# Eight 1000-row embedding lookups moved from indirect gathers to one-hot matmuls in float32r, with a denser feature layout and a reordered group pipeline

A Trainium2 kernel in raw Bass, reviewed for correctness before it was run.

## The reference

~~~python
import numpy as np
import jax
import jax.numpy as jnp
def _softmax(x, axis=-1):
    return jax.nn.softmax(x, axis=axis)
def _gelu(x):
    return jax.nn.gelu(x, approximate=True)
def _silu(x):
    return jax.nn.silu(x)
def _sigmoid(x):
    return jax.nn.sigmoid(x)
def _layernorm(x, axis=-1, eps=1e-05):
    m = jnp.mean(x, axis=axis, keepdims=True)
    v = jnp.var(x, axis=axis, keepdims=True)
    return (x - m) / jnp.sqrt(v + eps)
def _scatter_add(tgt, idx, src, axis=0):
    return tgt.at[idx].add(src)
def _segment_sum(src, seg, n):
    return jax.ops.segment_sum(src, seg, n)
kernel_name = 'mk_dlrm_tower_d1_rec_r8_579097'
def setup_inputs(seed: int=0):
    np.random.seed(seed)
    _w = jnp.asarray
    def _rec_inputs():
        import jax
        import jax.numpy as jnp
        _tk = jax.random.key(seed)
        ids = jnp.stack([jax.random.randint(jax.random.fold_in(_tk, 200 + f), (2048,), 0, v, jnp.int32) for f, v in enumerate([1250, 12500, 1250, 1250, 125000, 1250, 1000, 1000, 1250, 1000, 12500, 12500, 1000, 1250, 1000, 1000, 1250, 1000, 1000, 1250, 1000, 1000, 12500, 1250, 12500, 12500])], axis=1)
        tbl_0 = 0.05 * jax.random.normal(jax.random.fold_in(_tk, 500 + 0), (1250, 128), jnp.float32)
        tbl_1 = 0.05 * jax.random.normal(jax.random.fold_in(_tk, 500 + 1), (12500, 128), jnp.float32)
        tbl_2 = 0.05 * jax.random.normal(jax.random.fold_in(_tk, 500 + 2), (1250, 128), jnp.float32)
        tbl_3 = 0.05 * jax.random.normal(jax.random.fold_in(_tk, 500 + 3), (1250, 128), jnp.float32)
        tbl_4 = 0.05 * jax.random.normal(jax.random.fold_in(_tk, 500 + 4), (125000, 128), jnp.float32)
        tbl_5 = 0.05 * jax.random.normal(jax.random.fold_in(_tk, 500 + 5), (1250, 128), jnp.float32)
        tbl_6 = 0.05 * jax.random.normal(jax.random.fold_in(_tk, 500 + 6), (1000, 128), jnp.float32)
        tbl_7 = 0.05 * jax.random.normal(jax.random.fold_in(_tk, 500 + 7), (1000, 128), jnp.float32)
        tbl_8 = 0.05 * jax.random.normal(jax.random.fold_in(_tk, 500 + 8), (1250, 128), jnp.float32)
        tbl_9 = 0.05 * jax.random.normal(jax.random.fold_in(_tk, 500 + 9), (1000, 128), jnp.float32)
        tbl_10 = 0.05 * jax.random.normal(jax.random.fold_in(_tk, 500 + 10), (12500, 128), jnp.float32)
        tbl_11 = 0.05 * jax.random.normal(jax.random.fold_in(_tk, 500 + 11), (12500, 128), jnp.float32)
        tbl_12 = 0.05 * jax.random.normal(jax.random.fold_in(_tk, 500 + 12), (1000, 128), jnp.float32)
        tbl_13 = 0.05 * jax.random.normal(jax.random.fold_in(_tk, 500 + 13), (1250, 128), jnp.float32)
        tbl_14 = 0.05 * jax.random.normal(jax.random.fold_in(_tk, 500 + 14), (1000, 128), jnp.float32)
        tbl_15 = 0.05 * jax.random.normal(jax.random.fold_in(_tk, 500 + 15), (1000, 128), jnp.float32)
        tbl_16 = 0.05 * jax.random.normal(jax.random.fold_in(_tk, 500 + 16), (1250, 128), jnp.float32)
        tbl_17 = 0.05 * jax.random.normal(jax.random.fold_in(_tk, 500 + 17), (1000, 128), jnp.float32)
        tbl_18 = 0.05 * jax.random.normal(jax.random.fold_in(_tk, 500 + 18), (1000, 128), jnp.float32)
        tbl_19 = 0.05 * jax.random.normal(jax.random.fold_in(_tk, 500 + 19), (1250, 128), jnp.float32)
        tbl_20 = 0.05 * jax.random.normal(jax.random.fold_in(_tk, 500 + 20), (1000, 128), jnp.float32)
        tbl_21 = 0.05 * jax.random.normal(jax.random.fold_in(_tk, 500 + 21), (1000, 128), jnp.float32)
        tbl_22 = 0.05 * jax.random.normal(jax.random.fold_in(_tk, 500 + 22), (12500, 128), jnp.float32)
        tbl_23 = 0.05 * jax.random.normal(jax.random.fold_in(_tk, 500 + 23), (1250, 128), jnp.float32)
        tbl_24 = 0.05 * jax.random.normal(jax.random.fold_in(_tk, 500 + 24), (12500, 128), jnp.float32)
        tbl_25 = 0.05 * jax.random.normal(jax.random.fold_in(_tk, 500 + 25), (12500, 128), jnp.float32)
        _rk = jax.random.fold_in(_tk, 7)
        r_dense_features = 7.22013e-05 + 1.00017 * jax.random.normal(jax.random.fold_in(_rk, 101), (2048, 128), jnp.float32)
        W_top1 = 0.0456912 * jax.random.normal(jax.random.fold_in(_tk, 801), (479, 512), jnp.float32)
        W_top2 = 0.0441942 * jax.random.normal(jax.random.fold_in(_tk, 802), (512, 256), jnp.float32)
        W_top3 = 0.0625 * jax.random.normal(jax.random.fold_in(_tk, 803), (256, 1), jnp.float32)
        b_top1 = jnp.zeros((512,), jnp.float32)
        b_top2 = jnp.zeros((256,), jnp.float32)
        return (r_dense_features, ids, tbl_0, tbl_1, tbl_2, tbl_3, tbl_4, tbl_5, tbl_6, tbl_7, tbl_8, tbl_9, tbl_10, tbl_11, tbl_12, tbl_13, tbl_14, tbl_15, tbl_16, tbl_17, tbl_18, tbl_19, tbl_20, tbl_21, tbl_22, tbl_23, tbl_24, tbl_25, W_top1, b_top1, W_top2, b_top2, W_top3)
    r_dense_features, ids, tbl_0, tbl_1, tbl_2, tbl_3, tbl_4, tbl_5, tbl_6, tbl_7, tbl_8, tbl_9, tbl_10, tbl_11, tbl_12, tbl_13, tbl_14, tbl_15, tbl_16, tbl_17, tbl_18, tbl_19, tbl_20, tbl_21, tbl_22, tbl_23, tbl_24, tbl_25, W_top1, b_top1, W_top2, b_top2, W_top3 = _rec_inputs()
    def _L0_rec_setup():
        import jax, jax.numpy as jnp
        import numpy as np
        FEATURE_NUM = 27
        key = jax.random.key(seed)
        k1, k2 = jax.random.split(key)
        B, N, D = (8192, FEATURE_NUM - 1, 128)
        dense_features = jax.random.normal(k1, (B, D), dtype=jnp.float32)
        sparse_features = jax.random.normal(k2, (B, N, D), dtype=jnp.float32)
        return {'dense_features': dense_features, 'sparse_features': sparse_features}
    _L0_rec_all = _L0_rec_setup()
    _L0_rec_in = {k: v for k, v in _L0_rec_all.items() if k in ()}
    del _L0_rec_all
    return {'r_dense_features': r_dense_features, 'ids': ids, 'tbl_0': tbl_0, 'tbl_1': tbl_1, 'tbl_2': tbl_2, 'tbl_3': tbl_3, 'tbl_4': tbl_4, 'tbl_5': tbl_5, 'tbl_6': tbl_6, 'tbl_7': tbl_7, 'tbl_8': tbl_8, 'tbl_9': tbl_9, 'tbl_10': tbl_10, 'tbl_11': tbl_11, 'tbl_12': tbl_12, 'tbl_13': tbl_13, 'tbl_14': tbl_14, 'tbl_15': tbl_15, 'tbl_16': tbl_16, 'tbl_17': tbl_17, 'tbl_18': tbl_18, 'tbl_19': tbl_19, 'tbl_20': tbl_20, 'tbl_21': tbl_21, 'tbl_22': tbl_22, 'tbl_23': tbl_23, 'tbl_24': tbl_24, 'tbl_25': tbl_25, 'W_top1': W_top1, 'b_top1': b_top1, 'W_top2': W_top2, 'b_top2': b_top2, 'W_top3': W_top3}
def reference(r_dense_features, ids, tbl_0, tbl_1, tbl_2, tbl_3, tbl_4, tbl_5, tbl_6, tbl_7, tbl_8, tbl_9, tbl_10, tbl_11, tbl_12, tbl_13, tbl_14, tbl_15, tbl_16, tbl_17, tbl_18, tbl_19, tbl_20, tbl_21, tbl_22, tbl_23, tbl_24, tbl_25, W_top1, b_top1, W_top2, b_top2, W_top3):
    import jax
    import jax.numpy as jnp
    def _L0_rec_ref(dense_features, sparse_features):
        import jax, jax.numpy as jnp
        import numpy as np
        FEATURE_NUM = 27
        combined = jnp.concatenate([dense_features[:, None, :], sparse_features], axis=1)
        interactions = jnp.einsum('bfd,bgd->bfg', combined, combined)
        iu, ju = jnp.triu_indices(FEATURE_NUM, k=1)
        return interactions[:, iu, ju]
    e = jnp.stack([tbl_0[ids[:, 0]], tbl_1[ids[:, 1]], tbl_2[ids[:, 2]], tbl_3[ids[:, 3]], tbl_4[ids[:, 4]], tbl_5[ids[:, 5]], tbl_6[ids[:, 6]], tbl_7[ids[:, 7]], tbl_8[ids[:, 8]], tbl_9[ids[:, 9]], tbl_10[ids[:, 10]], tbl_11[ids[:, 11]], tbl_12[ids[:, 12]], tbl_13[ids[:, 13]], tbl_14[ids[:, 14]], tbl_15[ids[:, 15]], tbl_16[ids[:, 16]], tbl_17[ids[:, 17]], tbl_18[ids[:, 18]], tbl_19[ids[:, 19]], tbl_20[ids[:, 20]], tbl_21[ids[:, 21]], tbl_22[ids[:, 22]], tbl_23[ids[:, 23]], tbl_24[ids[:, 24]], tbl_25[ids[:, 25]]], axis=1)
    z = _L0_rec_ref(r_dense_features, e)
    z = z.reshape(z.shape[0], -1)
    h = jnp.concatenate([z, r_dense_features], axis=1)
    h = jnp.maximum(h @ W_top1 + b_top1, 0.0)
    h = jnp.maximum(h @ W_top2 + b_top2, 0.0)
    y = h @ W_top3
    return y
_drawn_inputs = setup_inputs
def setup_inputs(seed=0):
    import zlib
    import numpy as np
    out = dict(_drawn_inputs(seed))
    spreads = {'b_top1': (0.0, 0.1), 'b_top2': (0.0, 0.1)}
    factors = {}
    for name, (base, spread) in spreads.items():
        noise = np.random.default_rng([zlib.crc32(name.encode()), seed]).standard_normal(out[name].shape)
        drawn = base * np.exp(spread * noise) if base else spread * noise
        out[name] = jnp.asarray(drawn.astype(out[name].dtype))
    for name, factor in factors.items():
        out[name] = (out[name] * factor).astype(out[name].dtype)
    return out
~~~

## The kernel before

This version passed the check below.

~~~python
import concourse.bass as bass
from concourse import mybir
from contextlib import ExitStack
BATCH = 2048
DIM = 128
N_TABLES = 26
FEATURES = N_TABLES + 1
HIDDEN1 = 512
HIDDEN2 = 256
TILE = 128
N_TILES = BATCH // TILE
SLOTS = 2
GROUPS = N_TILES // SLOTS
GCOLS = SLOTS * TILE
PER_BANK = 512 // TILE
T_BATCHES = -(-FEATURES // PER_BANK)
ROWS = 32
PACK = 128 // ROWS
GMM = TILE // PACK
CHUNK = 8
CHUNKS = GMM // CHUNK
PAIR_G = FEATURES - 1
PAIRS = FEATURES * (FEATURES - 1) // 2
PAIR_KT = -(-PAIRS // 128)
KT1 = PAIR_KT + 1
M1 = HIDDEN1 // 128
M2 = HIDDEN2 // 128
def pair_moves():
    moves, row = [], 0
    for f in range(FEATURES - 1):
        g = f
        while g < PAIR_G:
            n = min(PAIR_G - g, 128 - row % 128)
            moves.append((f, g, n, row // 128, row % 128))
            g += n
            row += n
    return moves
MOVES = pair_moves()
def build(nc, dense, ids, tables, w1, b1, w2, b2, w3, out):
    fp32 = mybir.dt.float32
    i32 = mybir.dt.int32
    ALU = mybir.AluOpType
    ACT = mybir.ActivationFunctionType
    dense_v = dense.rearrange("(p t) d -> p t d", t=N_TILES)
    ids_v = ids.rearrange("(p t) f -> p (t f)", t=N_TILES)
    out_v = out.rearrange("(p t) o -> p (t o)", t=N_TILES)
    ctx = ExitStack()
    with ctx:
        def sb(name, shape, dt=fp32):
            return ctx.enter_context(nc.sbuf_tensor(name, shape, dt))
        def pb(name, shape):
            return ctx.enter_context(nc.psum_tensor(name, shape, fp32))
        def sem(name):
            return ctx.enter_context(nc.semaphore(name))
        ids_all = sb("ids_all", [128, N_TILES * N_TABLES], i32)
        ids_tile = sb("ids_tile", [128, SLOTS, N_TABLES], i32)
        emb = sb("emb", [128, SLOTS, N_TABLES, DIM])
        dns = sb("dns", [128, SLOTS, DIM])
        featT = [sb(f"featT{b}", [128, TILE, ROWS]) for b in range(SLOTS)]
        denseT = sb("denseT", [128, BATCH])
        gram = sb("gram", [PAIR_G, PAIR_G, GCOLS])
        pairsT = sb("pairsT", [128, PAIR_KT, GCOLS])
        h1 = sb("h1", [128, M1, GCOLS])
        h2 = sb("h2", [128, M2, GCOLS])
        y = sb("y", [128, N_TILES])
        w1_sb = sb("w1_sb", [128, KT1, HIDDEN1])
        w2_sb = sb("w2_sb", [128, M1, HIDDEN2])
        w3_sb = sb("w3_sb", [128, M2])
        b1_sb = sb("b1_sb", [128, M1])
        b2_sb = sb("b2_sb", [128, M2])
        ident = sb("ident", [128, 128])
        ps_t = [pb(f"ps_t{i}", [128, PER_BANK, TILE]) for i in range(2)]
        ps_g = [pb(f"ps_g{i}", [128, CHUNK, 128]) for i in range(2)]
        ps_m = [pb(f"ps_m{i}", [128, 512]) for i in range(2)]
        ids_loaded = sem("ids_loaded")
        ids_copied = sem("ids_copied")
        pool_passed = sem("pool_passed")
        sp_passed = sem("sp_passed")
        gathered = [sem(f"gathered{b}") for b in range(SLOTS)]
        dense_loaded = [sem(f"dense_loaded{b}") for b in range(SLOTS)]
        weights_loaded = sem("weights_loaded")
        biases_loaded = sem("biases_loaded")
        ident_ready = sem("ident_ready")
        pads_zeroed = sem("pads_zeroed")
        transposed = sem("transposed")
        feat_copied = sem("feat_copied")
        gram_made = sem("gram_made")
        gram_copied = sem("gram_copied")
        pairs_packed = sem("pairs_packed")
        h1_made = sem("h1_made")
        h1_copied = sem("h1_copied")
        h2_made = sem("h2_made")
        h2_copied = sem("h2_copied")
        y_made = sem("y_made")
        y_copied = sem("y_copied")
        out_stored = sem("out_stored")
        block = ctx.enter_context(nc.Block())
        @block.sync
        def _(sp):
            def load_dense(t, b):
                sp.dma_start(dns[:, b, :], dense_v[:, bass.ds(t, 1), :]).then_inc(dense_loaded[b], 16)
            def pack_pairs(q, first=False):
                sp.wait_ge(gram_copied, SLOTS * CHUNKS * (q + 1))
                sp.sem_inc(sp_passed)
                if not first:
                    sp.wait_ge(h1_made, M1 * q)
                    sp.sem_inc(sp_passed)
                for f, g, n, kt, row in MOVES:
                    sp.dma_start(pairsT[row:row + n, kt, :], gram[f:f + 1, g:g + n, :]).then_inc(pairs_packed, 16)
            def next_dense(q):
                for b in range(SLOTS):
                    sp.wait_ge(transposed, T_BATCHES * (SLOTS * q + b + 1))
                    sp.sem_inc(sp_passed)
                    load_dense(SLOTS * (q + 1) + b, b)
            sp.dma_start(ids_all[:, :], ids_v).then_inc(ids_loaded, 16)
            for b in range(SLOTS):
                load_dense(b, b)
            for kt in range(PAIR_KT):
                n = min(128, PAIRS - kt * 128)
                sp.dma_start(w1_sb[0:n, kt, :], w1[kt * 128:kt * 128 + n, :]).then_inc(weights_loaded, 16)
            sp.dma_start(w1_sb[:, PAIR_KT, :], w1[PAIRS:PAIRS + DIM, :]).then_inc(weights_loaded, 16)
            sp.dma_start(w2_sb[:, :, :], w2.rearrange("(k p) n -> p k n", p=128)).then_inc(weights_loaded, 16)
            next_dense(0)
            pack_pairs(0, first=True)
            with sp.Fori(1, GROUPS - 1) as q:
                next_dense(q)
                pack_pairs(q)
            pack_pairs(GROUPS - 1)
            sp.wait_ge(y_copied, GROUPS)
            sp.dma_start(out_v, y[:, :]).then_inc(out_stored, 16)
            sp.wait_ge(out_stored, 16)
        @block.gpsimd
        def _(pool):
            pool.memset(ident[:, :], 0.0).then_inc(ident_ready, 1)
            pool.wait_ge(ident_ready, 1)
            pool.affine_select(out=ident[:, :], in_=ident[:, :], compare_op=ALU.not_equal, fill=1.0,
                               base=0, pattern=[[-1, 128]], channel_multiplier=1).then_inc(ident_ready, 1)
            def gather(q, b, first=False):
                t = SLOTS * q + b
                if not first:
                    pool.wait_ge(transposed, T_BATCHES * (t - SLOTS + 1))
                    pool.sem_inc(pool_passed)
                pool.tensor_copy(ids_tile[:, b, :], ids_all[:, bass.ds(t * N_TABLES, N_TABLES)]).then_inc(ids_copied, 1)
                pool.wait_ge(ids_copied, t + 1)
                pool.sem_inc(pool_passed)
                for f in range(N_TABLES):
                    pool.indirect_dma_start(
                        out=emb[:, b, f, :], out_offset=None, in_=tables[f][:, :],
                        in_offset=bass.IndirectOffsetOnAxis(ap=ids_tile[:, b, f:f + 1], axis=0),
                    ).then_inc(gathered[b], 16)
            pool.wait_ge(ids_loaded, 16)
            for b in range(SLOTS):
                gather(0, b, first=True)
            with pool.Fori(1, GROUPS) as q:
                for b in range(SLOTS):
                    gather(q, b)
        @block.tensor
        def _(pe):
            def transposes(q, b, first=False):
                pe.wait_ge(gathered[b], 16 * N_TABLES * (q + 1))
                pe.wait_ge(dense_loaded[b], 16 * (q + 1))
                for i in range(T_BATCHES):
                    n = b * T_BATCHES + i
                    if not (first and n < 2):
                        pe.wait_ge(feat_copied, SLOTS * T_BATCHES * q + n - 1)
                    for k in range(min(PER_BANK, FEATURES - i * PER_BANK)):
                        f = i * PER_BANK + k
                        src = dns[:, b, :] if f == 0 else emb[:, b, f - 1, :]
                        last = nc.tensor.transpose(ps_t[n % 2][:, k, :], src, ident[:, :])
                    last.then_inc(transposed, 1)
            def gram_products(q, b, first=False):
                pe.wait_ge(feat_copied, T_BATCHES * (SLOTS * q + b + 1))
                for c in range(CHUNKS):
                    n = b * CHUNKS + c
                    if not (first and n < 2):
                        pe.wait_ge(gram_copied, SLOTS * CHUNKS * q + n - 1)
                    for k in range(CHUNK):
                        s = (c * CHUNK + k) * PACK
                        last = nc.tensor.matmul(ps_g[n % 2][:, k, 0:PACK * PAIR_G], featT[b][:, s:s + PACK, :],
                                                featT[b][:, s:s + PACK, 1:FEATURES], start=True, stop=True)
                    last.then_inc(gram_made, 1)
            def layer1(q, first=False):
                pe.wait_ge(pairs_packed, 16 * len(MOVES) * (q + 1))
                for m in range(M1):
                    if m >= 2:
                        pe.wait_ge(h1_copied, M1 * q + m - 1)
                    elif not first and m == 0:
                        pe.wait_ge(y_copied, q)
                    elif not first and m == 1:
                        pe.wait_ge(h2_copied, M2 * q)
                    for kt in range(KT1):
                        n = min(128, PAIRS - kt * 128) if kt < PAIR_KT else 128
                        rhs = pairsT[0:n, kt, :] if kt < PAIR_KT else denseT[:, bass.ds(q * GCOLS, GCOLS)]
                        last = nc.tensor.matmul(ps_m[m % 2][:, 0:GCOLS], w1_sb[0:n, kt, m * 128:(m + 1) * 128], rhs,
                                                start=(kt == 0), stop=(kt == KT1 - 1))
                    last.then_inc(h1_made, 1)
            def layers23(q):
                for m in range(M2):
                    pe.wait_ge(h1_copied, M1 * (q + 1))
                    for kt in range(M1):
                        last = nc.tensor.matmul(ps_m[m % 2][:, 0:GCOLS], w2_sb[:, kt, m * 128:(m + 1) * 128],
                                                h1[:, kt, :], start=(kt == 0), stop=(kt == M1 - 1))
                    last.then_inc(h2_made, 1)
                pe.wait_ge(h2_copied, M2 * (q + 1))
                for b in range(SLOTS):
                    for kt in range(M2):
                        last = nc.tensor.matmul(ps_m[0][:, b:b + 1], h2[:, kt, b * TILE:(b + 1) * TILE],
                                                w3_sb[:, kt:kt + 1], start=(kt == 0), stop=(kt == M2 - 1))
                last.then_inc(y_made, 1)
            pe.wait_ge(ident_ready, 2)
            pe.wait_ge(pads_zeroed, SLOTS)
            for b in range(SLOTS):
                transposes(0, b, first=True)
                gram_products(0, b, first=True)
            pe.wait_ge(weights_loaded, 16 * (KT1 + 1))
            pe.wait_ge(biases_loaded, 48)
            transposes(1, 0)
            gram_products(1, 0)
            layer1(0, first=True)
            transposes(1, 1)
            gram_products(1, 1)
            layers23(0)
            with pe.Fori(2, GROUPS) as q:
                transposes(q, 0)
                gram_products(q, 0)
                layer1(q - 1)
                transposes(q, 1)
                gram_products(q, 1)
                layers23(q - 1)
            layer1(GROUPS - 1)
            layers23(GROUPS - 1)
        @block.vector
        def _(dve):
            for b in range(SLOTS):
                nc.vector.memset(featT[b][:, :, FEATURES:ROWS], 0.0).then_inc(pads_zeroed, 1)
            def copy_features(q, b, first=False):
                if not first:
                    dve.wait_ge(gram_made, CHUNKS * (SLOTS * (q - 1) + b + 1))
                for i in range(T_BATCHES):
                    n = b * T_BATCHES + i
                    dve.wait_ge(transposed, SLOTS * T_BATCHES * q + n + 1)
                    k = min(PER_BANK, FEATURES - i * PER_BANK)
                    if i == 0:
                        nc.vector.tensor_copy(denseT[:, bass.ds(q * GCOLS + b * TILE, TILE)], ps_t[n % 2][:, 0, :])
                    nc.vector.tensor_copy(
                        featT[b][:, :, i * PER_BANK:i * PER_BANK + k].rearrange("d s f -> d f s"),
                        ps_t[n % 2][:, 0:k, :]).then_inc(feat_copied, 1)
            for b in range(SLOTS):
                copy_features(0, b, first=True)
            with dve.Fori(1, GROUPS) as q:
                for b in range(SLOTS):
                    copy_features(q, b)
        @block.scalar
        def _(act):
            with nc.allow_non_contiguous_dma(reason="768 bias values, once"):
                act.dma_start(b1_sb[:, :], b1.rearrange("(m p) -> p m", p=128)).then_inc(biases_loaded, 16)
                act.dma_start(b2_sb[:, :], b2.rearrange("(m p) -> p m", p=128)).then_inc(biases_loaded, 16)
                act.dma_start(w3_sb[:, :], w3.rearrange("(m p) o -> p (m o)", p=128)).then_inc(biases_loaded, 16)
            def copy_gram(q, b, first=False):
                if b == 0 and not first:
                    act.wait_ge(pairs_packed, 16 * len(MOVES) * q)
                for c in range(CHUNKS):
                    n = b * CHUNKS + c
                    act.wait_ge(gram_made, SLOTS * CHUNKS * q + n + 1)
                    cols = gram[:, :, b * TILE + c * CHUNK * PACK:b * TILE + (c + 1) * CHUNK * PACK]
                    cols = cols.rearrange("f g (k s) -> f s k g", s=PACK)
                    for s in range(PACK):
                        last = nc.scalar.activation(
                            cols[:, s, :, :], ps_g[n % 2][s * ROWS:s * ROWS + PAIR_G, :, s * PAIR_G:(s + 1) * PAIR_G],
                            ACT.Copy)
                    last.then_inc(gram_copied, 1)
            def relu1(q):
                for m in range(M1):
                    act.wait_ge(h1_made, M1 * q + m + 1)
                    nc.scalar.activation(h1[:, m, :], ps_m[m % 2][:, 0:GCOLS], ACT.Relu,
                                         bias=b1_sb[:, m:m + 1]).then_inc(h1_copied, 1)
            def relu2(q):
                for m in range(M2):
                    act.wait_ge(h2_made, M2 * q + m + 1)
                    nc.scalar.activation(h2[:, m, :], ps_m[m % 2][:, 0:GCOLS], ACT.Relu,
                                         bias=b2_sb[:, m:m + 1]).then_inc(h2_copied, 1)
                act.wait_ge(y_made, q + 1)
                nc.scalar.activation(y[:, bass.ds(q * SLOTS, SLOTS)], ps_m[0][:, 0:SLOTS], ACT.Copy).then_inc(y_copied, 1)
            for b in range(SLOTS):
                copy_gram(0, b, first=True)
            act.wait_ge(biases_loaded, 48)
            with act.Fori(1, GROUPS) as q:
                copy_gram(q, 0)
                relu1(q - 1)
                copy_gram(q, 1)
                relu2(q - 1)
            relu1(GROUPS - 1)
            relu2(GROUPS - 1)
def kernel(**inputs):
    import numpy as _np
    import concourse.bacc as _bacc
    from concourse import mybir as _mybir
    from concourse.bass_utils import run_bass_kernel_spmd as _run
    nc = _bacc.Bacc("TRN2", target_bir_lowering=False, num_devices=1)
    names = ["r_dense_features", "ids"] + [f"tbl_{f}" for f in range(N_TABLES)]
    names += ["W_top1", "b_top1", "W_top2", "b_top2", "W_top3"]
    arrays, args = {}, {}
    for name in names:
        a = _np.ascontiguousarray(inputs[name])
        arrays[f"in_{name}_dram"] = a
        args[name] = nc.dram_tensor(f"in_{name}_dram", a.shape, _mybir.dt.from_np(a.dtype), kind="ExternalInput").ap()
    out = nc.dram_tensor("out_0_dram", (BATCH, 1), _mybir.dt.float32, kind="ExternalOutput").ap()
    build(nc, args["r_dense_features"], args["ids"], [args[f"tbl_{f}"] for f in range(N_TABLES)], args["W_top1"],
          args["b_top1"], args["W_top2"], args["b_top2"], args["W_top3"], out)
    r = _run(nc, [arrays], core_ids=[0])
    return r.results[0]["out_0_dram"]
~~~

## The change

The change cuts the indirect gathers per tile from 26 to 18. Eight of the 1000-row tables stay in SBUF, split into a float32r high part and a float32r remainder, and their rows are selected by one-hot matmuls that write already transposed features. The ids are spread over partitions by a matmul against an identity and compared with a row number per partition. The host permutes the id columns and the W_top1 rows to match the new feature order. `featT` is packed at 27 columns per sample, and the tensor, vector and scalar streams are reordered so that the id spreading and the MLP share `ps_m`.

~~~diff
--- before.py
+++ after.py
@@ -2,19 +2,34 @@
 from concourse import mybir
 from contextlib import ExitStack
 BATCH = 2048
 DIM = 128
-N_TABLES = 26
+TABLE_ROWS = [1250, 12500, 1250, 1250, 125000, 1250, 1000, 1000, 1250, 1000, 12500, 12500, 1000,
+              1250, 1000, 1000, 1250, 1000, 1000, 1250, 1000, 1000, 12500, 1250, 12500, 12500]
+N_TABLES = len(TABLE_ROWS)
 FEATURES = N_TABLES + 1
 HIDDEN1 = 512
 HIDDEN2 = 256
 TILE = 128
 N_TILES = BATCH // TILE
 SLOTS = 2
 GROUPS = N_TILES // SLOTS
 GCOLS = SLOTS * TILE
+N_ONEHOT = 8
+SMALL = min(TABLE_ROWS)
+ONEHOT_TABLES = [f for f in range(N_TABLES) if TABLE_ROWS[f] == SMALL][:N_ONEHOT]
+GATHERED_TABLES = [f for f in range(N_TABLES) if f not in ONEHOT_TABLES]
+N_GATHERED = len(GATHERED_TABLES)
+TABLE_ORDER = GATHERED_TABLES + ONEHOT_TABLES
+SPLIT = N_GATHERED + 1
+OH_ROWS = 8
+OH_PARTS = SMALL // OH_ROWS
+OH_PER_BANK = 512 // GCOLS
+OH_BANKS = N_ONEHOT // OH_PER_BANK
+STAGES = 6
 PER_BANK = 512 // TILE
-T_BATCHES = -(-FEATURES // PER_BANK)
+T_BATCHES = -(-SPLIT // PER_BANK)
+T_USES = OH_BANKS + SLOTS * T_BATCHES
 ROWS = 32
 PACK = 128 // ROWS
 GMM = TILE // PACK
 CHUNK = 8
@@ -35,10 +50,20 @@
             g += n
             row += n
     return moves
 MOVES = pair_moves()
+def w1_rows():
+    place = [0] + [f + 1 for f in TABLE_ORDER]
+    start = [f * (2 * FEATURES - f - 1) // 2 for f in range(FEATURES)]
+    rows = []
+    for i in range(FEATURES):
+        for j in range(i + 1, FEATURES):
+            f, g = sorted((place[i], place[j]))
+            rows.append(start[f] + g - f - 1)
+    return rows + list(range(PAIRS, PAIRS + DIM))
 def build(nc, dense, ids, tables, w1, b1, w2, b2, w3, out):
     fp32 = mybir.dt.float32
+    fp32r = mybir.dt.float32r
     i32 = mybir.dt.int32
     ALU = mybir.AluOpType
     ACT = mybir.ActivationFunctionType
     dense_v = dense.rearrange("(p t) d -> p t d", t=N_TILES)
@@ -52,14 +77,22 @@
             return ctx.enter_context(nc.psum_tensor(name, shape, fp32))
         def sem(name):
             return ctx.enter_context(nc.semaphore(name))
         ids_all = sb("ids_all", [128, N_TILES * N_TABLES], i32)
-        ids_tile = sb("ids_tile", [128, SLOTS, N_TABLES], i32)
-        emb = sb("emb", [128, SLOTS, N_TABLES, DIM])
+        ids_tile = sb("ids_tile", [128, SLOTS, N_GATHERED], i32)
+        ids_cast = sb("ids_cast", [128, SLOTS, N_ONEHOT], fp32r)
+        emb = sb("emb", [128, SLOTS, N_GATHERED, DIM])
         dns = sb("dns", [128, SLOTS, DIM])
-        featT = [sb(f"featT{b}", [128, TILE, ROWS]) for b in range(SLOTS)]
+        featT = sb("featT", [128, SLOTS, TILE * FEATURES + ROWS - FEATURES])
         denseT = sb("denseT", [128, BATCH])
-        gram = sb("gram", [PAIR_G, PAIR_G, GCOLS])
+        gram_all = sb("gram", [128, PAIR_G * GCOLS])
+        gram = gram_all[0:PAIR_G, :].rearrange("f (g n) -> f g n", g=PAIR_G)
+        stage = gram_all[0:OH_PARTS, 0:STAGES * OH_ROWS * DIM].rearrange("p (i n) -> p i n", i=STAGES)
+        table_high = sb("table_high", [OH_PARTS, N_ONEHOT, OH_ROWS * DIM], fp32r)
+        table_low = sb("table_low", [OH_PARTS, N_ONEHOT, OH_ROWS * DIM], fp32r)
+        row_id_int = sb("row_id_int", [128, OH_ROWS], i32)
+        row_id = sb("row_id", [128, OH_ROWS])
+        onehot = sb("onehot", [128, 2, OH_ROWS, GCOLS], fp32r)
         pairsT = sb("pairsT", [128, PAIR_KT, GCOLS])
         h1 = sb("h1", [128, M1, GCOLS])
         h2 = sb("h2", [128, M2, GCOLS])
         y = sb("y", [128, N_TILES])
@@ -68,9 +101,10 @@
         w3_sb = sb("w3_sb", [128, M2])
         b1_sb = sb("b1_sb", [128, M1])
         b2_sb = sb("b2_sb", [128, M2])
         ident = sb("ident", [128, 128])
-        ps_t = [pb(f"ps_t{i}", [128, PER_BANK, TILE]) for i in range(2)]
+        ident_r = sb("ident_r", [128, 128], fp32r)
+        ps_t = [pb(f"ps_t{i}", [128, PER_BANK * TILE]) for i in range(2)]
         ps_g = [pb(f"ps_g{i}", [128, CHUNK, 128]) for i in range(2)]
         ps_m = [pb(f"ps_m{i}", [128, 512]) for i in range(2)]
         ids_loaded = sem("ids_loaded")
         ids_copied = sem("ids_copied")
@@ -81,8 +115,17 @@
         weights_loaded = sem("weights_loaded")
         biases_loaded = sem("biases_loaded")
         ident_ready = sem("ident_ready")
         pads_zeroed = sem("pads_zeroed")
+        row_ids_made = sem("row_ids_made")
+        setup_done = sem("setup_done")
+        stage_loaded = [sem(f"stage_loaded{i}") for i in range(N_ONEHOT)]
+        high_made = sem("high_made")
+        low_made = sem("low_made")
+        ids_casted = sem("ids_casted")
+        ids_spread = sem("ids_spread")
+        onehot_made = sem("onehot_made")
+        onehot_used = sem("onehot_used")
         transposed = sem("transposed")
         feat_copied = sem("feat_copied")
         gram_made = sem("gram_made")
         gram_copied = sem("gram_copied")
@@ -111,11 +154,19 @@
                 for b in range(SLOTS):
                     sp.wait_ge(transposed, T_BATCHES * (SLOTS * q + b + 1))
                     sp.sem_inc(sp_passed)
                     load_dense(SLOTS * (q + 1) + b, b)
+            def load_table(i):
+                sp.dma_start(stage[:, i % STAGES, :], tables[ONEHOT_TABLES[i]].rearrange(
+                    "(p k) d -> p (k d)", k=OH_ROWS)).then_inc(stage_loaded[i], 16)
             sp.dma_start(ids_all[:, :], ids_v).then_inc(ids_loaded, 16)
             for b in range(SLOTS):
                 load_dense(b, b)
+            for i in range(N_ONEHOT):
+                if i >= STAGES:
+                    sp.wait_ge(high_made, i - STAGES + 1)
+                    sp.wait_ge(low_made, i - STAGES + 1)
+                load_table(i)
             for kt in range(PAIR_KT):
                 n = min(128, PAIRS - kt * 128)
                 sp.dma_start(w1_sb[0:n, kt, :], w1[kt * 128:kt * 128 + n, :]).then_inc(weights_loaded, 16)
             sp.dma_start(w1_sb[:, PAIR_KT, :], w1[PAIRS:PAIRS + DIM, :]).then_inc(weights_loaded, 16)
@@ -134,19 +185,20 @@
             pool.memset(ident[:, :], 0.0).then_inc(ident_ready, 1)
             pool.wait_ge(ident_ready, 1)
             pool.affine_select(out=ident[:, :], in_=ident[:, :], compare_op=ALU.not_equal, fill=1.0,
                                base=0, pattern=[[-1, 128]], channel_multiplier=1).then_inc(ident_ready, 1)
+            pool.iota(row_id_int[:, :], pattern=[[1, OH_ROWS]], base=0, channel_multiplier=OH_ROWS).then_inc(row_ids_made, 1)
             def gather(q, b, first=False):
                 t = SLOTS * q + b
                 if not first:
                     pool.wait_ge(transposed, T_BATCHES * (t - SLOTS + 1))
                     pool.sem_inc(pool_passed)
-                pool.tensor_copy(ids_tile[:, b, :], ids_all[:, bass.ds(t * N_TABLES, N_TABLES)]).then_inc(ids_copied, 1)
+                pool.tensor_copy(ids_tile[:, b, :], ids_all[:, bass.ds(t * N_TABLES, N_GATHERED)]).then_inc(ids_copied, 1)
                 pool.wait_ge(ids_copied, t + 1)
                 pool.sem_inc(pool_passed)
-                for f in range(N_TABLES):
+                for f in range(N_GATHERED):
                     pool.indirect_dma_start(
-                        out=emb[:, b, f, :], out_offset=None, in_=tables[f][:, :],
+                        out=emb[:, b, f, :], out_offset=None, in_=tables[GATHERED_TABLES[f]][:, :],
                         in_offset=bass.IndirectOffsetOnAxis(ap=ids_tile[:, b, f:f + 1], axis=0),
                     ).then_inc(gathered[b], 16)
             pool.wait_ge(ids_loaded, 16)
             for b in range(SLOTS):
@@ -155,40 +207,65 @@
                 for b in range(SLOTS):
                     gather(q, b)
         @block.tensor
         def _(pe):
-            def transposes(q, b, first=False):
-                pe.wait_ge(gathered[b], 16 * N_TABLES * (q + 1))
+            def spread_ids(i):
+                for b in range(SLOTS):
+                    last = nc.tensor.matmul(ps_m[i % 2][:, b * TILE:(b + 1) * TILE],
+                                            ids_cast[:, b, i:i + 1].to_broadcast([128, 128]), ident_r[:, :],
+                                            start=True, stop=True)
+                last.then_inc(ids_spread, 1)
+            def spread_first_ids(q):
+                pe.wait_ge(ids_casted, q + 1)
+                for i in range(2):
+                    spread_ids(i)
+            def onehot_products(q, first=False):
+                for i in range(N_ONEHOT):
+                    j, k = i // OH_PER_BANK, i % OH_PER_BANK
+                    pe.wait_ge(onehot_made, N_ONEHOT * q + i + 1)
+                    if first:
+                        pe.wait_ge(high_made, i + 1)
+                        pe.wait_ge(low_made, i + 1)
+                    if k == 0 and not (first and j < 2):
+                        pe.wait_ge(feat_copied, T_USES * q + j - 1)
+                    for r in range(OH_ROWS):
+                        for part in (table_high, table_low):
+                            last = nc.tensor.matmul(
+                                ps_t[j % 2][:, k * GCOLS:(k + 1) * GCOLS], part[:, i, r * DIM:(r + 1) * DIM],
+                                onehot[0:OH_PARTS, i % 2, r, :], start=(r == 0 and part is table_high),
+                                stop=(r == OH_ROWS - 1 and part is table_low))
+                    last.then_inc(onehot_used, 1)
+                    if i + 2 < N_ONEHOT:
+                        spread_ids(i + 2)
+            def transposes(q, b):
+                pe.wait_ge(gathered[b], 16 * N_GATHERED * (q + 1))
                 pe.wait_ge(dense_loaded[b], 16 * (q + 1))
                 for i in range(T_BATCHES):
-                    n = b * T_BATCHES + i
-                    if not (first and n < 2):
-                        pe.wait_ge(feat_copied, SLOTS * T_BATCHES * q + n - 1)
-                    for k in range(min(PER_BANK, FEATURES - i * PER_BANK)):
+                    n = OH_BANKS + b * T_BATCHES + i
+                    pe.wait_ge(feat_copied, T_USES * q + n - 1)
+                    for k in range(min(PER_BANK, SPLIT - i * PER_BANK)):
                         f = i * PER_BANK + k
                         src = dns[:, b, :] if f == 0 else emb[:, b, f - 1, :]
-                        last = nc.tensor.transpose(ps_t[n % 2][:, k, :], src, ident[:, :])
+                        last = nc.tensor.transpose(ps_t[n % 2][:, k * TILE:(k + 1) * TILE], src, ident[:, :])
                     last.then_inc(transposed, 1)
             def gram_products(q, b, first=False):
-                pe.wait_ge(feat_copied, T_BATCHES * (SLOTS * q + b + 1))
+                pe.wait_ge(feat_copied, T_USES * q + OH_BANKS + T_BATCHES * (b + 1))
                 for c in range(CHUNKS):
                     n = b * CHUNKS + c
                     if not (first and n < 2):
                         pe.wait_ge(gram_copied, SLOTS * CHUNKS * q + n - 1)
                     for k in range(CHUNK):
                         s = (c * CHUNK + k) * PACK
-                        last = nc.tensor.matmul(ps_g[n % 2][:, k, 0:PACK * PAIR_G], featT[b][:, s:s + PACK, :],
-                                                featT[b][:, s:s + PACK, 1:FEATURES], start=True, stop=True)
+                        samples = featT[:, b, s * FEATURES:(s + PACK) * FEATURES].rearrange("d (s f) -> d s f", s=PACK)
+                        padded = bass.AP(featT, featT[:, b, s * FEATURES:].offset, [featT[:, b, :].ap[0], [FEATURES, PACK], [1, ROWS]])
+                        last = nc.tensor.matmul(ps_g[n % 2][:, k, 0:PACK * PAIR_G], padded, samples[:, :, 1:FEATURES],
+                                                start=True, stop=True)
                     last.then_inc(gram_made, 1)
-            def layer1(q, first=False):
+            def layer1(q):
                 pe.wait_ge(pairs_packed, 16 * len(MOVES) * (q + 1))
                 for m in range(M1):
                     if m >= 2:
                         pe.wait_ge(h1_copied, M1 * q + m - 1)
-                    elif not first and m == 0:
-                        pe.wait_ge(y_copied, q)
-                    elif not first and m == 1:
-                        pe.wait_ge(h2_copied, M2 * q)
                     for kt in range(KT1):
                         n = min(128, PAIRS - kt * 128) if kt < PAIR_KT else 128
                         rhs = pairsT[0:n, kt, :] if kt < PAIR_KT else denseT[:, bass.ds(q * GCOLS, GCOLS)]
                         last = nc.tensor.matmul(ps_m[m % 2][:, 0:GCOLS], w1_sb[0:n, kt, m * 128:(m + 1) * 128], rhs,
@@ -206,57 +283,106 @@
                     for kt in range(M2):
                         last = nc.tensor.matmul(ps_m[0][:, b:b + 1], h2[:, kt, b * TILE:(b + 1) * TILE],
                                                 w3_sb[:, kt:kt + 1], start=(kt == 0), stop=(kt == M2 - 1))
                 last.then_inc(y_made, 1)
-            pe.wait_ge(ident_ready, 2)
-            pe.wait_ge(pads_zeroed, SLOTS)
-            for b in range(SLOTS):
-                transposes(0, b, first=True)
-                gram_products(0, b, first=True)
+                pe.wait_ge(y_copied, q + 1)
+            pe.wait_ge(setup_done, 3)
+            spread_first_ids(0)
+            onehot_products(0, first=True)
+            transposes(0, 0)
+            gram_products(0, 0, first=True)
+            spread_first_ids(1)
+            transposes(0, 1)
+            gram_products(0, 1)
             pe.wait_ge(weights_loaded, 16 * (KT1 + 1))
-            pe.wait_ge(biases_loaded, 48)
-            transposes(1, 0)
-            gram_products(1, 0)
-            layer1(0, first=True)
-            transposes(1, 1)
-            gram_products(1, 1)
-            layers23(0)
-            with pe.Fori(2, GROUPS) as q:
+            with pe.Fori(1, GROUPS - 1) as q:
+                onehot_products(q)
                 transposes(q, 0)
                 gram_products(q, 0)
                 layer1(q - 1)
+                layers23(q - 1)
+                spread_first_ids(q + 1)
                 transposes(q, 1)
                 gram_products(q, 1)
-                layers23(q - 1)
+            onehot_products(GROUPS - 1)
+            transposes(GROUPS - 1, 0)
+            gram_products(GROUPS - 1, 0)
+            layer1(GROUPS - 2)
+            layers23(GROUPS - 2)
+            transposes(GROUPS - 1, 1)
+            gram_products(GROUPS - 1, 1)
             layer1(GROUPS - 1)
             layers23(GROUPS - 1)
         @block.vector
         def _(dve):
-            for b in range(SLOTS):
-                nc.vector.memset(featT[b][:, :, FEATURES:ROWS], 0.0).then_inc(pads_zeroed, 1)
-            def copy_features(q, b, first=False):
+            def cast_ids(q):
+                src = ids_all[:, bass.ds(q * SLOTS * N_TABLES, SLOTS * N_TABLES)].rearrange("p (b f) -> p b f", b=SLOTS)
+                nc.vector.tensor_copy(ids_cast[:, :, :], src[:, :, N_GATHERED:N_TABLES]).then_inc(ids_casted, 1)
+            def make_onehot(q, i):
+                dve.wait_ge(ids_spread, N_ONEHOT * q + i + 1)
+                if not (isinstance(q, int) and q == 0 and i < 2):
+                    dve.wait_ge(onehot_used, N_ONEHOT * q + i - 1)
+                nc.vector.tensor_tensor(
+                    onehot[:, i % 2, :, :], ps_m[i % 2][:, 0:GCOLS].unsqueeze(1).to_broadcast([128, OH_ROWS, GCOLS]),
+                    row_id[:, :].unsqueeze(2).to_broadcast([128, OH_ROWS, GCOLS]), ALU.is_equal).then_inc(onehot_made, 1)
+            def features(f, n):
+                return featT[:, :, 0:TILE * FEATURES].rearrange("d b (s f) -> d f b s", f=FEATURES)[:, f:f + n, :, :]
+            def copy_products(q, first=False):
                 if not first:
-                    dve.wait_ge(gram_made, CHUNKS * (SLOTS * (q - 1) + b + 1))
+                    dve.wait_ge(gram_made, SLOTS * CHUNKS * q)
+                for j in range(OH_BANKS):
+                    for i in range(OH_PER_BANK * j + 2, min(OH_PER_BANK * (j + 1) + 2, N_ONEHOT)):
+                        make_onehot(q, i)
+                    dve.wait_ge(onehot_used, N_ONEHOT * q + OH_PER_BANK * (j + 1))
+                    nc.vector.tensor_copy(
+                        features(SPLIT + OH_PER_BANK * j, OH_PER_BANK),
+                        ps_t[j % 2][:, :].rearrange("d (f b s) -> d f b s", f=OH_PER_BANK, b=SLOTS)).then_inc(feat_copied, 1)
+            def copy_transposes(q, b):
                 for i in range(T_BATCHES):
-                    n = b * T_BATCHES + i
-                    dve.wait_ge(transposed, SLOTS * T_BATCHES * q + n + 1)
-                    k = min(PER_BANK, FEATURES - i * PER_BANK)
+                    n = OH_BANKS + b * T_BATCHES + i
+                    dve.wait_ge(transposed, SLOTS * T_BATCHES * q + b * T_BATCHES + i + 1)
+                    k = min(PER_BANK, SPLIT - i * PER_BANK)
+                    src = ps_t[n % 2][:, 0:k * TILE].rearrange("d (f s) -> d f s", f=k)
                     if i == 0:
-                        nc.vector.tensor_copy(denseT[:, bass.ds(q * GCOLS + b * TILE, TILE)], ps_t[n % 2][:, 0, :])
-                    nc.vector.tensor_copy(
-                        featT[b][:, :, i * PER_BANK:i * PER_BANK + k].rearrange("d s f -> d f s"),
-                        ps_t[n % 2][:, 0:k, :]).then_inc(feat_copied, 1)
-            for b in range(SLOTS):
-                copy_features(0, b, first=True)
-            with dve.Fori(1, GROUPS) as q:
-                for b in range(SLOTS):
-                    copy_features(q, b)
+                        nc.vector.tensor_copy(denseT[:, bass.ds(q * GCOLS + b * TILE, TILE)], src[:, 0, :])
+                    nc.vector.tensor_copy(features(i * PER_BANK, k)[:, :, b, :], src).then_inc(feat_copied, 1)
+            def first_onehots(q):
+                cast_ids(q)
+                for i in range(2):
+                    make_onehot(q, i)
+            nc.vector.memset(featT[:, :, TILE * FEATURES:], 0.0).then_inc(setup_done, 1)
+            dve.wait_ge(row_ids_made, 1)
+            nc.vector.tensor_copy(row_id[:, :], row_id_int[:, :]).then_inc(setup_done, 1)
+            dve.wait_ge(ident_ready, 2)
+            nc.vector.tensor_copy(ident_r[:, :], ident[:, :]).then_inc(setup_done, 1)
+            dve.wait_ge(ids_loaded, 16)
+            dve.wait_ge(setup_done, 3)
+            first_onehots(0)
+            for i in range(N_ONEHOT):
+                dve.wait_ge(high_made, i + 1)
+                nc.vector.tensor_sub(table_low[:, i, :], stage[:, i % STAGES, :],
+                                     table_high[:, i, :].bitcast(fp32)).then_inc(low_made, 1)
+            copy_products(0, first=True)
+            copy_transposes(0, 0)
+            first_onehots(1)
+            copy_transposes(0, 1)
+            with dve.Fori(1, GROUPS - 1) as q:
+                copy_products(q)
+                copy_transposes(q, 0)
+                first_onehots(q + 1)
+                copy_transposes(q, 1)
+            copy_products(GROUPS - 1)
+            copy_transposes(GROUPS - 1, 0)
+            copy_transposes(GROUPS - 1, 1)
         @block.scalar
         def _(act):
             with nc.allow_non_contiguous_dma(reason="768 bias values, once"):
                 act.dma_start(b1_sb[:, :], b1.rearrange("(m p) -> p m", p=128)).then_inc(biases_loaded, 16)
                 act.dma_start(b2_sb[:, :], b2.rearrange("(m p) -> p m", p=128)).then_inc(biases_loaded, 16)
                 act.dma_start(w3_sb[:, :], w3.rearrange("(m p) o -> p (m o)", p=128)).then_inc(biases_loaded, 16)
+            for i in range(N_ONEHOT):
+                act.wait_ge(stage_loaded[i], 16)
+                nc.scalar.activation(table_high[:, i, :], stage[:, i % STAGES, :], ACT.Copy).then_inc(high_made, 1)
             def copy_gram(q, b, first=False):
                 if b == 0 and not first:
                     act.wait_ge(pairs_packed, 16 * len(MOVES) * q)
                 for c in range(CHUNKS):
@@ -280,16 +406,17 @@
                     nc.scalar.activation(h2[:, m, :], ps_m[m % 2][:, 0:GCOLS], ACT.Relu,
                                          bias=b2_sb[:, m:m + 1]).then_inc(h2_copied, 1)
                 act.wait_ge(y_made, q + 1)
                 nc.scalar.activation(y[:, bass.ds(q * SLOTS, SLOTS)], ps_m[0][:, 0:SLOTS], ACT.Copy).then_inc(y_copied, 1)
+            act.wait_ge(low_made, N_ONEHOT)
             for b in range(SLOTS):
                 copy_gram(0, b, first=True)
             act.wait_ge(biases_loaded, 48)
             with act.Fori(1, GROUPS) as q:
                 copy_gram(q, 0)
                 relu1(q - 1)
+                relu2(q - 1)
                 copy_gram(q, 1)
-                relu2(q - 1)
             relu1(GROUPS - 1)
             relu2(GROUPS - 1)
 def kernel(**inputs):
     import numpy as _np
@@ -300,9 +427,14 @@
     names = ["r_dense_features", "ids"] + [f"tbl_{f}" for f in range(N_TABLES)]
     names += ["W_top1", "b_top1", "W_top2", "b_top2", "W_top3"]
     arrays, args = {}, {}
     for name in names:
-        a = _np.ascontiguousarray(inputs[name])
+        a = inputs[name]
+        if name == "ids":
+            a = a[:, TABLE_ORDER]
+        if name == "W_top1":
+            a = a[w1_rows()]
+        a = _np.ascontiguousarray(a)
         arrays[f"in_{name}_dram"] = a
         args[name] = nc.dram_tensor(f"in_{name}_dram", a.shape, _mybir.dt.from_np(a.dtype), kind="ExternalInput").ap()
     out = nc.dram_tensor("out_0_dram", (BATCH, 1), _mybir.dt.float32, kind="ExternalOutput").ap()
     build(nc, args["r_dense_features"], args["ids"], [args[f"tbl_{f}"] for f in range(N_TABLES)], args["W_top1"],
~~~

## The check

The check is the build for the chip, then a run in the instruction-level simulator with its race detector on. The run must end, and the outputs must be finite and agree with the reference within bounds. The ways it can end:

A. it passes
B. a data race: two accesses to the same memory (SBUF, PSUM or DRAM) that nothing orders, a PSUM bank conflict among them
C. a semaphore race: a wait that different increments can meet, or an increment or clear that is not ordered with a wait and can change what the wait sees
D. deadlock or hang: instructions wait on each other for ever, whether the build finds the cycle, the simulator stops, or the run times out
E. NaN or inf turns up in an output or on the way
F. wrong values: finite, but they differ from the reference by more than the check allows
G. a read of memory that was never written or still holds another tile's data, or an access out of bounds
H. the build refuses the kernel: no space, an operand or instruction that the hardware rules do not allow, or a check of the builder such as low-precision accumulation
I. the chip stops the program with an error

## The review, before the run

**Constants.** N_GATHERED=18, SPLIT=19, T_BATCHES=5, OH_BANKS=4, T_USES=14, CHUNKS=4, GROUPS=8. PSUM still takes 2+4+2=8 banks. SBUF comes to about 184 KiB per partition, which fits.

**ps_t.** T_USES is even, so bank parity holds across groups.
- The one-hot wait `T_USES * q + j - 1` and the transpose wait `T_USES * q + n - 1` both ask for the copy of the bank's previous use.
- DVE copies a one-hot bank only after `onehot_used` reaches 8q+2(j+1), so both halves are finished.
- The second half's `start` clears the written-bits of the whole bank but not its data (the Trainium skill, "PSUM — Partial Sum Buffer"). The first group is already closed, so this is safe.

**ps_m, shared by the id spreading, layers 1 to 3 and y.**
- `spread_ids(i + 2)` follows `onehot_made >= 8q+i+1`, so DVE has finished reading that bank.
- `layer1(q-1)` comes after all eight `onehot_made` waits of group q. The dropped waits for m=0 and m=1 are covered by the `h2_copied` wait in `layers23` of the group before and the `y_copied` wait that now ends it.
- `spread_first_ids(q + 1)` comes after `layers23(q-1)`, which now ends with `pe.wait_ge(y_copied, q + 1)`. The h2 copies were awaited before that.

**ids_cast and onehot.** `cast_ids(q+1)` follows `make_onehot(q, 7)`, which waited for `ids_spread` 8q+8, so every read of the old ids has ended. Each `onehot` slot is rewritten only after `onehot_used >= 8q+i-1`. The `ids_casted` wait is q+1 against one increment per group.

**featT.**
- DVE waits for `gram_made >= 8q` before any feature write of group q.
- The gram waits of 14q+9 and 14q+14 cover the four one-hot copies plus the slot's transposes.
- The hand-built `padded` pattern ends at 127*27+32=3461, exactly the slot width.
- Its five extra rows per sample are the next sample's features or the zeroed tail. ACT reads only 26 of each 32 output rows, so they are never used.

**stage over gram.** 6*1024 columns fit in 6656. Reload of a slot waits on both `high_made` and `low_made`. ACT waits `low_made >= 8` before its first gram write. Each table has its own load semaphore.

**Dropped PE waits.**
- `biases_loaded`: `w3_sb` is read after `h2_copied`, and ACT makes that increment only after waiting 48.
- `ident_ready` and the pads are covered by `setup_done >= 3`, whose last increment follows DVE's `ident_ready` wait.

**Deadlock.** In trip q, PE runs one-hots, slot 0, `layer1`, `layers23`, spread, slot 1. ACT runs gram 0, relu1, relu2, gram 1. DVE runs products, slot 0, next one-hots, slot 1. SP packs group q-1 before it waits on group q's transposes. The peeled trips 0 and 7 match. The setup chain from the first one-hots to the `low_made` increments to table loads 6 and 7 has no cycle.

**Indices.** `row_id` is 8p+r, and the table load `(p k) d` puts row 8p+k at partition p. The id columns and tables both follow TABLE_ORDER. `w1_rows` maps each new pair to its sorted old pair and gives 351+128 rows. The unused partitions 125 to 127 are excluded from the product.

**Numerics.** Ids up to 999 need ten significant bits, and each one-hot column picks one row. High plus low restores nearly all of fp32, provided writes to float32r tiles round.

**Least trust.** The build-facing novelties deserve the least trust: the float32r stationary operand with step 0 (`to_broadcast([128, 128])`), the overlapping stationary pattern, and rearranging after a dynamic slice. Every float32r operand has a compute producer writing that dtype, and the operand dtypes match. On the host side, `a[w1_rows()]` indexes with a plain list, which is fine for NumPy inputs.

Chances: A 0.73, B 0.06, C 0.02, D 0.04, E 0.01, F 0.05, G 0.02, H 0.06, I 0.01.

Forecast: A

## The result

The version was refused by the build.

~~~text
AssertionError: matmul: the stationary operand (lhsT) lowers to [[6922, 128], [27, 4], [1, 32]], which must be a [K, M] pattern with exactly one free dimension (got 3 dims including the partition dim); slice or rearrange lhsT so its free dims merge (the compiler back end: "RHS AP can only have one free dimension")
  line 440, in kernel: build(nc, args["r_dense_features"], args["ids"], [args[f"tbl_{f}"] for f in range(N_TABLES)], args["W_top1"],
  line 209, in build: @block.tensor
  line 292, in _: gram_products(0, 0, first=True)
  line 260, in gram_products: last = nc.tensor.matmul(ps_g[n % 2][:, k, 0:PACK * PAIR_G], padded, samples[:, :, 1:FEATURES],
~~~

## The repair

A later version passed the same check. Against the failing version:

~~~diff
--- before.py
+++ after.py
@@ -82,7 +82,7 @@
         ids_cast = sb("ids_cast", [128, SLOTS, N_ONEHOT], fp32r)
         emb = sb("emb", [128, SLOTS, N_GATHERED, DIM])
         dns = sb("dns", [128, SLOTS, DIM])
-        featT = sb("featT", [128, SLOTS, TILE * FEATURES + ROWS - FEATURES])
+        featT = sb("featT", [128, SLOTS, TILE, ROWS])
         denseT = sb("denseT", [128, BATCH])
         gram_all = sb("gram", [128, PAIR_G * GCOLS])
         gram = gram_all[0:PAIR_G, :].rearrange("f (g n) -> f g n", g=PAIR_G)
@@ -255,10 +255,8 @@
                         pe.wait_ge(gram_copied, SLOTS * CHUNKS * q + n - 1)
                     for k in range(CHUNK):
                         s = (c * CHUNK + k) * PACK
-                        samples = featT[:, b, s * FEATURES:(s + PACK) * FEATURES].rearrange("d (s f) -> d s f", s=PACK)
-                        padded = bass.AP(featT, featT[:, b, s * FEATURES:].offset, [featT[:, b, :].ap[0], [FEATURES, PACK], [1, ROWS]])
-                        last = nc.tensor.matmul(ps_g[n % 2][:, k, 0:PACK * PAIR_G], padded, samples[:, :, 1:FEATURES],
-                                                start=True, stop=True)
+                        last = nc.tensor.matmul(ps_g[n % 2][:, k, 0:PACK * PAIR_G], featT[:, b, s:s + PACK, :],
+                                                featT[:, b, s:s + PACK, 1:FEATURES], start=True, stop=True)
                     last.then_inc(gram_made, 1)
             def layer1(q):
                 pe.wait_ge(pairs_packed, 16 * len(MOVES) * (q + 1))
@@ -325,7 +323,7 @@
                     onehot[:, i % 2, :, :], ps_m[i % 2][:, 0:GCOLS].unsqueeze(1).to_broadcast([128, OH_ROWS, GCOLS]),
                     row_id[:, :].unsqueeze(2).to_broadcast([128, OH_ROWS, GCOLS]), ALU.is_equal).then_inc(onehot_made, 1)
             def features(f, n):
-                return featT[:, :, 0:TILE * FEATURES].rearrange("d b (s f) -> d f b s", f=FEATURES)[:, f:f + n, :, :]
+                return featT[:, :, :, f:f + n].rearrange("d b s f -> d f b s")
             def copy_products(q, first=False):
                 if not first:
                     dve.wait_ge(gram_made, SLOTS * CHUNKS * q)
@@ -349,7 +347,7 @@
                 cast_ids(q)
                 for i in range(2):
                     make_onehot(q, i)
-            nc.vector.memset(featT[:, :, TILE * FEATURES:], 0.0).then_inc(setup_done, 1)
+            nc.vector.memset(featT[:, :, :, FEATURES:ROWS], 0.0).then_inc(setup_done, 1)
             dve.wait_ge(row_ids_made, 1)
             nc.vector.tensor_copy(row_id[:, :], row_id_int[:, :]).then_inc(setup_done, 1)
             dve.wait_ge(ident_ready, 2)
~~~

## Which parts matter

Each of these was run through the same check:

- only the part of the repair at lines 85 to 85 (from `featT = sb("featT", [128, SLOTS, TILE * FEATURES + ROWS - FEATURES])`) of the failing version: was refused by the build ("ValueError: Input dims and shape must have the same length. input_dims = [["d"], ["s", "f"]], input_shape = [128, 108, 32] /   line 440, in kernel: build(nc, args["r_dense_features"], args["ids"], [args[f"tbl_{f}"] for f in range(N_TABLES)], args["W_top1"], /   line 209, in build: @block.tensor")
- only the part of the repair at lines 258 to 261 (from `samples = featT[:, b, s * FEATURES:(s + PACK) * FEATURES].rearrange("d`) of the failing version: was refused by the build ("IndexError: too many indices for AP: access pattern is 3-dimensional, but 4 were indexed /   line 438, in kernel: build(nc, args["r_dense_features"], args["ids"], [args[f"tbl_{f}"] for f in range(N_TABLES)], args["W_top1"], /   line 209, in build: @block.tensor")
- the repair without its part at lines 85 to 85 (from `featT = sb("featT", [128, SLOTS, TILE * FEATURES + ROWS - FEATURES])`) of the failing version: was refused by the build ("IndexError: too many indices for AP: access pattern is 3-dimensional, but 4 were indexed /   line 438, in kernel: build(nc, args["r_dense_features"], args["ids"], [args[f"tbl_{f}"] for f in range(N_TABLES)], args["W_top1"], /   line 209, in build: @block.tensor")
- the repair without its part at lines 258 to 261 (from `samples = featT[:, b, s * FEATURES:(s + PACK) * FEATURES].rearrange("d`) of the failing version: was refused by the build ("ValueError: Input dims and shape must have the same length. input_dims = [["d"], ["s", "f"]], input_shape = [128, 108, 32] /   line 440, in kernel: build(nc, args["r_dense_features"], args["ids"], [args[f"tbl_{f}"] for f in range(N_TABLES)], args["W_top1"], /   line 209, in build: @block.tensor")
- the repair without its part at lines 328 to 328 (from `return featT[:, :, 0:TILE * FEATURES].rearrange("d b (s f) -> d f b s"`) of the failing version: was refused by the build ("IndexError: slice (Some(0), Some(3456), None) for dimension 2 is out of range [0, 128] for [128, 2, 128, 32] /   line 313, in build: @block.vector /   line 362, in _: copy_products(0, first=True)")
- the repair without its part at lines 352 to 352 (from `nc.vector.memset(featT[:, :, TILE * FEATURES:], 0.0).then_inc(setup_do`) of the failing version: was refused by the build ("IndexError: slice (Some(3456), None, None) for dimension 2 is out of range [0, 128] for [128, 2, 128, 32] /   line 438, in kernel: build(nc, args["r_dense_features"], args["ids"], [args[f"tbl_{f}"] for f in range(N_TABLES)], args["W_top1"], /   line 313, in build: @block.vector")

## Why

**The fault.** The change stores `featT` at 27 columns per sample (`TILE * FEATURES + ROWS - FEATURES` = 3456 + 5 = 3461 per slot). It still wants a 32-column stationary block per sample, so that each sample's gram rows start at a multiple of `ROWS`. It gets this with a hand-built overlapping pattern:

`padded = bass.AP(featT, featT[:, b, s * FEATURES:].offset, [featT[:, b, :].ap[0], [FEATURES, PACK], [1, ROWS]])`

The partition step is 2 * 3461 = 6922. The free dims are step 27 count 4, then step 1 count 32. These are the numbers in the message: `[[6922, 128], [27, 4], [1, 32]]`.

Two adjacent free dims, each with a count above 1, merge into one only when the outer step equals the inner step times the inner count. Here that product is 1 * 32 = 32 and the outer step is 27. The dims stay apart and the builder refuses the stationary operand, which must have "exactly one free dimension".

In the version before, `featT[b][:, s:s + PACK, :]` had outer step 32 and inner count 32. It merged into one run of 128 columns and passed.

**Order of events.** The body of `@block.tensor` calls `spread_first_ids(0)`, `onehot_products(0, first=True)` and `transposes(0, 0)` before `gram_products(0, 0, first=True)`. The trace names that last call. The one-hot matmuls, the step-0 broadcast stationary operand and the transposes had therefore already been accepted.

The moving operand is not the cause. In the passing version before, `featT[b][:, s:s + PACK, 1:FEATURES]` also had two free dims that do not merge, step 32 count 4 and step 1 count 26. The repair uses the same form again.

**The repair.** `featT` becomes `[128, SLOTS, TILE, ROWS]`, and the stationary operand becomes `featT[:, b, s:s + PACK, :]`. Outer step 32 matches inner count 32, so the operand is one run of 128 columns. This pair removes the fault.

The other two edits follow the new shape. `features` now slices the last dim. The memset now zeroes columns 27 to 31 of every sample, which the padded operand reads.

It is a cure and not a silencing: the operand really is contiguous again. The gram rows also land where the scalar engine reads them, `s * ROWS:s * ROWS + PAIR_G`. The cost is 8192 instead of 6922 fp32 elements per partition.

**What the partial runs show.** All six were refused.
- The new shape with the old operand lines failed in the rearrange, because 4 * 27 = 108 entries of a 128-by-32 slot arrive as `[128, 108, 32]`.
- The new operand lines with the old shape failed with "too many indices for AP".
- Leaving out the `features` edit or the memset edit gave a slice out of range, at 3456.

So the four edits must go together. These failures are about indexing and shapes. None of them shows the one-free-dimension refusal again; that rests on the first message. The last two stopped in `@block.vector`, after `@block.tensor` had been built with the new operand, so the merged operand was accepted there as in the passing repair.

**Not settled.** No run shows whether 27-wide storage could be kept with another operand, for example four separate 32-column matmuls per group (not run). Since the build stopped first, the failing version's own semaphores and values were never simulated. The repaired version, which keeps the same waits and the same one-hot path, passed.

## On a chip

The kernel would not reach a chip: the builder refuses it, and its message quotes the compiler back end as having the same limit. No run shown here tells what the silicon would do with such a stationary operand.

## The review in hindsight

The review looked at the faulty line and checked something else. "The hand-built `padded` pattern ends at 127*27+32=3461, exactly the slot width" proves that the pattern stays in bounds, and the next line proves that its extra rows are never used. Neither asks whether the operand is a legal stationary one.

"Least trust" then named "the overlapping stationary pattern", which was the right place. The sentence that follows, "Every float32r operand has a compute producer writing that dtype, and the operand dtypes match", is about dtypes and says nothing on the pattern. H got 0.06.

The code held a hint. The old layout padded every sample to `ROWS`, so four samples formed one run of 128 columns. The other stationary slices in the changed kernel have a single free dim; only `padded` has two with steps 27 and 1. The Trainium skill, "TensorE: Matmul & The Clock Gate", also describes the weights by a single column step, though only as a condition of the fast weight load.

The rest of the review agrees with the repaired version's pass.

## What to carry to other kernels

For every matmul operand whose layout a change touches, write out the step and count pairs and merge them by hand: outer step must equal inner step times inner count. In a plain matmul like this one (the FP8 DoubleRow mode takes a different pattern) the stationary operand must end with one free dimension, while the moving operand here was accepted with two. When a change removes padding, ask what the padding made contiguous. A pattern that is in bounds and gives the right values can still be one the instruction cannot take.
